# A change to a kernel

A Trainium2 kernel in raw Bass. Each change is traced through the code before it is run; then its result is given, and at the end why.

## The inputs

From the reference program:

~~~python
kernel_name = 'mk_decoder_postln_d4_seqx_r8_ed93b0'
~~~

The reference program's inputs, by name, type and shape:

~~~text
x: float32 [4, 512, 128]
ctx_768: float32 [4, 77, 96]
L0_attn_Wq: float32 [128, 128]
L0_attn_gq: float32 [128]
L0_attn_bq: float32 [128]
L0_attn_Wk: float32 [128, 128]
L0_attn_gk: float32 [128]
L0_attn_bk: float32 [128]
L0_attn_Wv: float32 [128, 128]
L0_attn_gv: float32 [128]
L0_attn_bv: float32 [128]
L0_attn_Wp: float32 [128, 128]
L0_attn_bp: float32 [128]
L0_xattn_Wq: float32 [128, 128]
L0_xattn_bq: float32 [128]
L0_xattn_Wkv: float32 [256, 96]
L0_xattn_bkv: float32 [256]
L0_xattn_Wo: float32 [128, 128]
L0_xattn_bo: float32 [128]
L0_ffn_ln1_weight: float32 [128]
L0_ffn_ln1_bias: float32 [128]
L0_ffn_ln2_weight: float32 [128]
L0_ffn_ln2_bias: float32 [128]
L0_ffn_qkv_weight: float32 [192, 128]
L0_ffn_proj_weight: float32 [128, 128]
L0_ffn_router_weight: float32 [8, 128]
L0_ffn_moe_w1: float32 [8, 128, 256]
L0_ffn_moe_w2: float32 [8, 256, 128]
L1_attn_Win: float32 [128, 128]
L1_attn_b_in: float32 [128]
L1_attn_Wg: float32 [128, 128]
L1_attn_bg: float32 [128]
L1_attn_Wout: float32 [128, 128]
L1_attn_bout: float32 [128]
L1_attn_convw: float32 [128, 3]
L1_attn_convb: float32 [128]
L1_attn_A: float32 [128, 16]
L1_attn_Wb: float32 [128, 16]
L1_attn_bb: float32 [16]
L1_attn_Wc: float32 [128, 16]
L1_attn_bc: float32 [16]
L1_attn_Wdt: float32 [128, 128]
L1_attn_bdt: float32 [128]
L1_xattn_Wq: float32 [128, 128]
L1_xattn_bq: float32 [128]
L1_xattn_Wk: float32 [96, 128]
L1_xattn_bk: float32 [128]
L1_xattn_Wv: float32 [96, 128]
L1_xattn_bv: float32 [128]
L1_xattn_Wo: float32 [128, 128]
L1_xattn_bo: float32 [128]
L1_ffn_ln1_w: float32 [128]
L1_ffn_ln2_w: float32 [128]
L1_ffn_wq: float32 [128, 128]
L1_ffn_wk: float32 [128, 128]
L1_ffn_wv: float32 [128, 128]
L1_ffn_wo: float32 [128, 128]
L1_ffn_gate_w: float32 [8, 128]
L1_ffn_w1: float32 [8, 256, 128]
L1_ffn_w2: float32 [8, 128, 256]
L1_ffn_w3: float32 [8, 256, 128]
L2_attn_w_qkv: float32 [128, 16, 192]
L2_attn_b_qkv: float32 [16, 192]
L2_attn_w_out: float32 [16, 64, 128]
L2_attn_b_out: float32 [128]
L2_xattn_Wq: float32 [128, 512]
L2_xattn_Wk: float32 [96, 512]
L2_xattn_Wv: float32 [96, 512]
L2_xattn_Wout: float32 [512, 128]
L2_xattn_bout: float32 [128]
L2_ffn_g1: float32 [128]
L2_ffn_g2: float32 [128]
L2_ffn_wq: float32 [128, 128]
L2_ffn_wk: float32 [128, 32]
L2_ffn_wv: float32 [128, 32]
L2_ffn_wo: float32 [128, 128]
L2_ffn_gate: float32 [128, 4]
L2_ffn_w1: float32 [4, 128, 384]
L2_ffn_w2: float32 [4, 384, 128]
L2_ffn_w3: float32 [4, 128, 384]
L3_attn_Wq: float32 [128, 128]
L3_attn_Wk: float32 [128, 128]
L3_attn_Wv: float32 [128, 128]
L3_attn_Wr: float32 [128, 128]
L3_xattn_Wq: float32 [128, 1024]
L3_xattn_Wk: float32 [96, 1024]
L3_xattn_Wv: float32 [96, 1024]
L3_xattn_Wo: float32 [1024, 128]
L3_xattn_bo: float32 [128]
L3_xattn_q_down: float32 [128, 32]
L3_xattn_q_up: float32 [32, 1024]
L3_xattn_q_alpha: float32 [1]
L3_xattn_k_down: float32 [96, 32]
L3_xattn_k_up: float32 [32, 1024]
L3_xattn_k_alpha: float32 [1]
L3_xattn_v_down: float32 [96, 32]
L3_xattn_v_up: float32 [32, 1024]
L3_xattn_v_alpha: float32 [1]
L3_xattn_o_down: float32 [1024, 32]
L3_xattn_o_up: float32 [32, 128]
L3_xattn_o_alpha: float32 [1]
L3_xattn_Wk_ipa: float32 [96, 1024]
L3_xattn_Wv_ipa: float32 [96, 1024]
L3_ffn_router_weight: float32 [16, 128]
L3_ffn_e_bias: float32 [16]
L3_ffn_gate_w: float32 [16, 64, 128]
L3_ffn_up_w: float32 [16, 64, 128]
L3_ffn_down_w: float32 [16, 128, 64]
L3_ffn_sh_gate_w: float32 [128, 128]
L3_ffn_sh_up_w: float32 [128, 128]
L3_ffn_sh_down_w: float32 [128, 128]
~~~

## The kernel

This version passes the check below. Parts that the changes do not touch are left out, as marked.

~~~python
import math
from contextlib import ExitStack, contextmanager
from dataclasses import dataclass
import numpy as np
import concourse.bass as bass
from concourse import mybir
F32 = mybir.dt.float32
BF16 = mybir.dt.bfloat16
ALU = mybir.AluOpType
ACT = mybir.ActivationFunctionType
AX = mybir.AxisListType
FIRST, LAST = 0, 12
B, N, D = 4, 512, 128
TOK = B * N
TILES = TOK // 128
QT = N // 128
CTX, CD = 77, 96
# ... lines 18 to 61 left out
def pieces(stage, a):
# ... lines 63 to 88 left out
    if stage == "L1_ffn":
        return dict(n1w=g("ln1_w").reshape(-1, 1), n2w=g("ln2_w").reshape(-1, 1),
                    wq=g("wq").T, wk=g("wk").T, wv=g("wv").T, wo=g("wo").T, router=g("gate_w").T,
                    w1=kv_cols(g("w1").transpose(0, 2, 1), 256), w3=kv_cols(g("w3").transpose(0, 2, 1), 256),
                    w2=rows_tiled(g("w2").transpose(0, 2, 1).reshape(-1, 128)))
# ... lines 94 to 105 left out
    if stage == "L2_ffn":
        cos, sin = rope_tables(8)
        return dict(n1w=g("g1").reshape(-1, 1), n2w=g("g2").reshape(-1, 1),
                    wq=g("wq"), wqt=half_turn(g("wq"), 8), wk=repeat_heads(g("wk")), wkt=repeat_heads(half_turn(g("wk"), 8)),
                    wv=g("wv"), wo=g("wo"),
                    router=g("gate"), w1=kv_cols(g("w1"), 384), w3=kv_cols(g("w3"), 384),
                    w2=rows_tiled(g("w2").reshape(-1, 128)), cos=cos, sin=sin)
# ... lines 113 to 124 left out
    gate, up = (g(n).reshape(8, 128, 128).transpose(2, 0, 1).reshape(128, 1024) for n in ("gate_w", "up_w"))
    return dict(router=g("router_weight").T, ebias=np.broadcast_to(g("e_bias"), (128, 16)),
                w1=np.concatenate([gate, g("sh_gate_w").T], 1), w3=np.concatenate([up, g("sh_up_w").T], 1),
                w2=np.concatenate([rows_tiled(g("down_w").transpose(0, 2, 1).reshape(1024, 128)), g("sh_down_w").T], 1))
# ... lines 129 to 143 left out
    before = np.broadcast_to((np.arange(16)[None, :] < np.arange(16)[:, None]).astype(np.float32).reshape(1, 256), (128, 256))
# ... lines 145 to 169 left out
def weights(k, i):
    where, tile = k.where[i], k.W[i % 2]
    get = {n: tile[0:r, c:c + w] for n, (r, c, w) in where.items()}
    def ready(eng):
        eng.wait_ge(k.w_loaded[i], 16)
# ... lines 175 to 188 left out
def normalise(k, i, src, dst, eps, rms=False, scale=None, shift=None, store=False, again=None, logits=None):
    nc = k.nc
    w, w_ready = weights(k, i)
    P = k.P
# ... lines 193 to 195 left out
    with ExitStack() as st, phase(k) as (block, s):
        sb = lambda n, *shape: st.enter_context(nc.sbuf_tensor(f"{n}_{k.serial}", [128, *shape], F32))
# ... lines 198 to 200 left out
        mul, add = (sb("mul", TILES), sb("add", TILES)) if again else (k.RS, nmr)
        turned_by_a = (0, 2)
        @block.sync
        def _(sp):
            if store:
                for c in QT_:
                    ts = slice(4 * c, 4 * c + 4)
                    sp.wait_ge(s("norm_v"), 2 * (c + 1))
                    sp.wait_ge(s("norm_a"), 2 * (c + 1))
                    sp.dma_start(k.out[:, ts, :], dst[:, ts, :]).then_inc(k.stored, 16)
                sp.wait_ge(k.stored, 64)
        def turned(eng, c):
            eng.wait_ge(s("turned"), c + 1)
            return k.XT[:, N * c:N * (c + 1)], P[:, c, :]
        @block.vector
        def _(v):
            n = [0]
            def step(ins):
                n[0] += 1
                ins.then_inc(s("small"), 1)
                v.wait_ge(s("small"), n[0])
# ... lines 222 to 230 left out
            def copy(c):
                o, i_ = turned(v, c)
                if scale is not None and shift is not None:
                    v.tensor_scalar(o, i_, w[scale], w[shift], ALU.mult, ALU.add).then_inc(s("xt_v"), 1)
                elif scale is not None:
                    v.tensor_scalar(o, i_, w[scale], None, ALU.mult).then_inc(s("xt_v"), 1)
# ... lines 237 to 267 left out
        def _(a):
            def apply(c):
                for t in on_a:
                    t += 4 * c
                    a.activation(dst[:, t, :], src[:, t, :], ACT.Identity, scale=mul[:, t:t + 1],
                                 bias=0.0 if rms else add[:, t:t + 1]).then_inc(s("norm_a"), 1)
            def copy(c):
                o, i_ = turned(a, c)
                a.activation(o, i_, ACT.Identity, scale=1.0 if scale is None else w[scale],
# ... lines 277 to 286 left out
            if not store and scale is not None:
# ... lines 288 to 297 left out
        def _(pe):
            if store:
                return
            for c in QT_:
                pe.wait_ge(s("norm_v"), 2 * (c + 1))
                pe.wait_ge(s("norm_a"), 2 * (c + 1))
                for t in QT_:
                    last = pe.transpose(P[:, c, 128 * t:128 * (t + 1)], dst[:, 4 * c + t, :], k.ident[:])
                last.then_inc(s("turned"), 1)
            if logits is None:
                return
            stage, width = logits
            wr, ready = weights(k, stage)
            ready(pe)
# ... lines 312 to 318 stand in the diff
def self_attention(k, i, causal, rope, vrep):
    nc, P = k.nc, k.P
    w, w_ready = weights(k, i)
    PAIRS, ROWS = NH // 2, 8 * len(PARTS)
    ITEMS, GROUPS = B * PAIRS, PAIRS // 2
    VH = NH // vrep
    SC = 8 ** -0.5
# ... lines 326 to 329 left out
    with ExitStack() as st, phase(k) as (block, s):
        sb = lambda n, *sh, dt=F32: st.enter_context(nc.sbuf_tensor(f"s{n}_{k.serial}", [128, *sh], dt))
        QA, KA = sb("qa", 2, PAIRS, N, dt=BF16), sb("ka", 2, PAIRS, N, dt=BF16)
        PT, VA = sb("pt", 3, 2, QT, N), sb("va", 2, QT, VH, 32)
        MB, MF = sb("mb", 2, QT, 128, dt=BF16), sb("mf", 2, QT, 2)
# ... lines 335 to 337 left out
        ZERO, ST = sb("zero", N, dt=BF16), sb("st", QT, 6)
# ... lines 339 to 364 left out
        for _, _, what, which in order:
# ... lines 366 to 371 left out
        def out_parts(eng, x, b):
            eng.wait_ge(s("cut_" + x), b + 1)
            eng.dma_start(scratch[x][128 * b:128 * (b + 1), :], PARTS_OF[:, "kq".index(x)].rearrange("p c n -> p (c n)")).then_inc(s("written_" + x), 16)
        def blank_rows(eng, b):
            eng.wait_ge(s("zero"), 1)
            for j in range(2):
                eng.dma_start(QA[64 * j + ROWS:64 * j + 64, b % 2], ZERO[0:64 - ROWS, :].unsqueeze(1).to_broadcast([64 - ROWS, PAIRS, N])).then_inc(
                    s(f"stack_q{b % 2}" if b else "early_q"), 16)
        def stacked(eng, x, b):
            y = "kq".index(x)
            eng.wait_ge(s("written_" + x), 16 * (b + 1))
            src = scratch[x][128 * b:128 * (b + 1), :].rearrange("(p j d) (c n) -> j c d p n", p=PAIRS, j=2, c=3)
            for first_, last_ in ((0, EARLY), (EARLY, PAIRS)) if b == 0 else ((0, PAIRS),):
                for j in range(2):
                    for c, pair in enumerate(PARTS):
                        eng.dma_start((KA, QA)[y][64 * j + 8 * c:64 * j + 8 * c + 8, b % 2, first_:last_], src[j, pair[1 - y], :, first_:last_]).then_inc(
                            s("early_" + x if b == 0 and first_ == 0 else f"stack_{x}{b % 2}"), 16)
        @block.sync
        def _(sp):
            blank_rows(sp, 0)
            blank_rows(sp, 1)
            out_parts(sp, "k", 0)
            sp.wait_ge(s("keys_ready"), 1)
            stacked(sp, "k", 0)
            for b in range(1, B):
                out_parts(sp, "k", b)
                if b == 1:
                    load_weights(k, i + 1)
                    sp.wait_ge(s("keys_ready"), 2)
                else:
                    sp.wait_ge(s("score_t"), QT * PAIRS * (b - 1))
                    blank_rows(sp, b)
                stacked(sp, "k", b)
                out_parts(sp, "q", b)
                stacked(sp, "q", b)
        @block.tensor
        def _(pe):
            w_ready(pe)
            taken = {"v": 0, "a": 0}
            def bank():
                for ch in "va":
                    if taken[ch]:
                        pe.wait_ge(s("out_" + ch), taken[ch])
# ... lines 415 to 510 left out
            def step(ins):
                own[0] += 1
                ins.then_inc(s("own"), 1)
                v.wait_ge(s("own"), own[0])
# ... lines 515 to 633 left out
        def _(g):
# ... lines 635 to 641 left out
            def step(ins):
                own[0] += 1
                ins.then_inc(s("own_g"), 1)
                g.wait_ge(s("own_g"), own[0])
# ... lines 646 to 657 left out
            def placed(n):
# ... lines 659 to 663 left out
                rows = MB[:, n % 2].rearrange("p t (j r) -> p t j r", j=2)
# ... lines 665 to 683 left out
def l2_attn(k, i):
    nc, P = k.nc, k.P
# ... lines 686 to 688 left out
    SC = 192 ** -0.5
    BANK_S, BANK_T, BANK_O, BANK_Y, BANK_P = 0, 2, 4, 6, 7
    start = [0, 128, 384, 768, 1280]
    with ExitStack() as st, phase(k) as (block, s):
        sb = lambda n, *sh: st.enter_context(nc.sbuf_tensor(f"d_{n}", [128, *sh], F32))
        BT = sb("bt", 4, 2, N)
        E, PT = sb("e", 2, 2, 1280), sb("pt", 2, 2, QT, N)
        QR, KR, RAW, MOVED = sb("qr", 2, N), sb("kr", 2, N), sb("raw", 2, 2, N), sb("moved", 2, 2, N)
        BY_COS, BY_SIN = sb("by_cos", 2, 2, N), sb("by_sin", 2, N)
        VP, OT = sb("vp", 3, QT, 128), sb("ot", 2, N)
        MN, SM, RC, CO = sb("mn", 2, QT, 2), sb("sm", 2, QT, 2), sb("rc", 2, QT, 2), sb("co", 128)
        ST = sb("st", QT, 6)
# ... lines 701 to 709 left out
        def _(sp):
            def distance(n):
                if n >= 4:
                    sp.wait_ge(s("biased"), 2 * QT * (n - 3))
                g = n % PAIRS
                sp.dma_start(BT[:, n % 4, :, :], k.alibi[:, 2 * g:2 * g + 2, :]).then_inc(s(f"bias_{n % 4}"), 16)
            for n in range(4):
                distance(n)
            load_weights(k, i + 1)
            for n in range(ITEMS):
                if 4 <= n + 1 < ITEMS:
                    distance(n + 1)
                for m in range(2):
                    sp.wait_ge(s("raw"), 2 * n + m + 1)
                    if n >= 2:
                        sp.wait_ge(s("by_sin"), 2 * (n - 2) + m + 1)
                    for r in range(4):
                        sp.dma_start(MOVED[32 * r:32 * r + 32, n % 2, m, :], RAW[32 * (r ^ 1):32 * (r ^ 1) + 32, n % 2, m, :]).then_inc(s(f"moved_{n % 2}{m}"), 16)
# ... lines 728 to 838 left out
                v.tensor_tensor(x, x, P[:, BANK_Y, :], ALU.add).then_inc(s("added"), 1)
# ... lines 840 to 904 left out
        def _(g):
            def rope(n, m):
                g.wait_ge(s("by_sin"), 2 * n + m + 1)
                if n >= 2:
                    g.wait_ge(s("score"), QT * (n - 1))
                g.tensor_tensor((QR, KR)[m][:, n % 2, :], BY_COS[:, n % 2, m, :], BY_SIN[:, m, :], ALU.add).then_inc(s("roped"), 1)
            def shares(n, j):
                u = QT - 1 - j
                g.wait_ge(s("recip"), QT * n + j + 1)
                for h in range(2):
                    e = piece(n, h, u)
                    last = g.tensor_tensor(e, e, RC[:, n % 2, u, h:h + 1].to_broadcast([128, 128 * (u + 1)]), ALU.mult)
                last.then_inc(s("shares"), 1)
            for n in range(ITEMS + 3):
                for j in range(QT):
                    if j % 2 == 1 and 0 <= n - 1 < ITEMS:
                        rope(n - 1, j // 2)
                    if j >= 1 and 0 <= n - 2 < ITEMS:
                        shares(n - 2, j - 1)
                    if j == 0 and 0 <= n - 3 < ITEMS:
                        shares(n - 3, QT - 1)
def merge_low_rank(k, i):
    w, w_ready = weights(k, i)
    P = k.P
    with k.nc.sbuf_tensor("al", [128, 4], F32) as al, phase(k) as (block, s):
        @block.tensor
        def _(pe):
            w_ready(pe)
            for c in range(8):
                last = pe.matmul(P[:, c // 4, 128 * (c % 4):128 * (c % 4 + 1)], w["ups"][0:RANK, 128 * c:128 * (c + 1)], w["downs"][0:RANK, :],
                                 start=True, stop=True)
                if c % 4 == 3:
                    last.then_inc(s("product"), 1)
            for n in (1, 2):
                r = slice(RANK * n, RANK * (n + 1))
                for u in range(2):
                    pe.matmul(P[0:CD, 2 * n + u, :], w["downs"][r, 0:CD], w["ups"][r, 512 * u:512 * (u + 1)],
                              start=True, stop=True).then_inc(s("product"), 1)
            for c in range(8):
                last = pe.matmul(P[:, 6 + c // 4, 128 * (c % 4):128 * (c % 4 + 1)], w["odt"][:, 128 * c:128 * (c + 1)], w["ou"],
                                 start=True, stop=True)
                if c % 4 == 3:
                    last.then_inc(s("product"), 1)
        @block.vector
        def _(v):
            w_ready(v)
            v.tensor_scalar(al[:], w["alpha"], 1.0 / RANK, None, ALU.mult).then_inc(s("al"), 1)
            v.wait_ge(s("al"), 1)
            for n in range(8):
                name, rows = (("wqt", 128), ("wk", CD), ("wv", CD), ("wo", 128))[n // 2]
                v.wait_ge(s("product"), n + 1)
                d = w[name][0:rows, 512 * (n % 2):512 * (n % 2 + 1)]
                v.scalar_tensor_tensor(d, P[0:rows, n, :], al[0:rows, n // 2:n // 2 + 1], d, ALU.mult, ALU.add)
@dataclass(frozen=True)
class Context:
# ... lines 960 to 967 left out
    def per(self):
        return 16 // self.heads
    @property
    def units(self):
# ... lines 972 to 978 left out
def context_attention(k, i, c):
    nc, P = k.nc, k.P
    w, w_ready = weights(k, i)
    U, UB, H, SC = c.units, c.in_batch, c.heads, c.dh ** -0.5
# ... lines 983 to 1004 left out
    with ExitStack() as st, phase(k) as (block, s):
        sb = lambda n, *sh: st.enter_context(nc.sbuf_tensor(f"x{n}_{k.serial}", [128, *sh], F32))
        ED = 3 if c.narrow else 2
        E, PT, VP = sb("e", ED, 16, CTX), sb("pt", 2, 10, 128), sb("vp", 2, 10, 128)
        PN = E if c.narrow else sb("pn", ED, 16 * CTX)
        ST = sb("st", c.per, 6)
        MX, SM, RC = (sb(n, 2, len(c.segs), 16) for n in ("mx", "sm", "rc"))
        if c.narrow:
            KT, VT = sb("kt", B * CTX), sb("vt", B * CTX)
            KB, VB, QB = sb("kb", 2, 4, CTX), sb("vb", 2, 16, CTX), sb("qb", 2, N)
        else:
            KT, VT = sb("kt", c.pairs, B * CTX), sb("vt", c.pairs, B * CTX)
# ... lines 1017 to 1019 left out
        outs = ["k"] if c.narrow else [f"k{p}" for p in range(c.pairs)]
        outs += [o.replace("k", "v") for o in outs]
        def turned(e, n):
            t, a, rows, _ = chunks[n]
# ... lines 1024 to 1030 left out
        def _(sp):
            load_weights(k, i + 1)
        @block.tensor
        def _(pe):
            w_ready(pe)
            for n, o in enumerate(outs):
# ... lines 1037 to 1040 left out
                dst = P[:, 4 + n % 4, 0:B * CTX]
# ... lines 1042 to 1077 left out
            def scores(n):
# ... lines 1079 to 1083 left out
                for f in range(2):
                    if n:
                        pe.wait_ge(s("sub"), 2 * (n - 1) + f + 1)
                    for m in (2 * f, 2 * f + 1):
                        t, h0 = n * c.per + 4 * m // H, 4 * m % H
                        if c.narrow:
                            rows = slice(32 * m, 32 * m + 32)
# ... lines 1091 to 1103 left out
            def result(n):
# ... lines 1105 to 1109 left out
                for t in range(c.per):
                    mine = [m for m, ch in enumerate(chunks) if ch[0] == t]
# ... lines 1112 to 1130 left out
        def prepared(eng, n, o):
            kind, p = o[0], int(o[1:] or 0)
            eng.wait_ge(s("prep"), n + 1)
            dst = KT if kind == "k" else VT
            return dst[:] if c.narrow else dst[:, p, :], P[:, 4 + n % 4, 0:B * CTX], w["b" + kind] if c.narrow else None
        @block.scalar
        def _(a):
# ... lines 1138 to 1145 left out
            def keys(b):
# ... lines 1147 to 1154 left out
                else:
                    a.activation(KP[:, b % 2, :].rearrange("p (u j) -> p u j", u=2), P[:, 4:6, 0:4 * CTX], ACT.Copy).then_inc(s("t_free"), 1)
# ... lines 1157 to 1180 left out
            def exponentials(n):
                for f in range(2):
                    a.wait_ge(s("sub"), 2 * n + f + 1)
                    e = E[:, n % ED, 8 * f:8 * f + 8, :].rearrange("p h j -> p (h j)")
                    a.activation(e, e, ACT.Exp, scale=SC).then_inc(s("exp"), 1)
# ... lines 1186 to 1199 left out
        def _(v):
            w_ready(v)
            v.tensor_tensor(k.X[:], k.X[:], w["bo"].unsqueeze(1).to_broadcast([128, TILES, D]), ALU.add).then_inc(s("biased"), 1)
            for n, o in enumerate(outs):
                if n % 2 == 1:
                    d, src, bias = prepared(v, n, o)
                    if bias is None:
                        v.tensor_copy(d, src).then_inc(s("prep_v"), 1)
                    else:
                        v.tensor_scalar(d, src, bias, None, ALU.add).then_inc(s("prep_v"), 1)
# ... lines 1210 to 1231 left out
            def sums(n, f):
                e = E[:, n % ED, 8 * f:8 * f + 8, :]
                v.wait_ge(s("exp"), 2 * n + f + 1)
                for g, (k0, k1) in enumerate(c.segs):
                    v.tensor_reduce(SM[:, n % 2, g, 8 * f:8 * f + 8], e[:, :, k0:k1], AX.X, ALU.add).then_inc(s("sum"), 1)
                ns[0] += len(c.segs)
            def add(n):
# ... lines 1239 to 1242 left out
                v.tensor_tensor(x, x, P[:, 7, 0:128 * c.per], ALU.add).then_inc(s("added"), 1)
                v.wait_ge(s("added"), n + 1)
                row_means(k, v, s, ST, k.X, range(c.per * n, c.per * (n + 1)), c.per * (n + 1))
            for n in range(U + LAG_X):
                if 0 <= n - LAG_X < U:
                    add(n - LAG_X)
                if n < U:
# ... lines 1250 to 1253 left out
                    v.wait_ge(s("sum"), ns[0])
# ... lines 1255 to 1258 left out
        def _(g):
# ... lines 1260 to 1263 left out
            def spread(dst, src, b, c0, n, done):
                heads = w["heads"][:, c0:c0 + n].unsqueeze(2).to_broadcast([128, n, CTX])
                g.tensor_tensor(dst[:, b % 2], src[:, CTX * b:CTX * (b + 1)].unsqueeze(1).to_broadcast([128, n, CTX]), heads, ALU.mult).then_inc(done, 1)
            def build_keys(b):
                if b >= 2:
                    if c.narrow:
                        g.wait_ge(s("s_full"), 2 * UB * (b - 1))
                    else:
                        g.wait_ge(s("t_full"), at[f"keys {b - 2}"] + 1)
                if c.narrow:
                    spread(KB, KT, b, NH, 4, s("built_k"))
                    return
                for f in range(2):
                    last = g.tensor_scalar(KB[:, b % 2, :, CTX * f:CTX * (f + 1)], KT[:, :, CTX * b:CTX * (b + 1)], w["heads"][:, f:f + 1], None, ALU.mult)
                last.then_inc(s("built_k"), 1)
            def build_values(b):
                if b >= 2:
                    g.wait_ge(s("t_full"), at[f"values {b - 2}"] + 1)
                if c.narrow:
                    spread(VB, VT, b, 0, NH, s("built_v"))
                    return
                vt = VT[:, :, CTX * b:CTX * (b + 1)]
                vl = VL[:, b % 2].rearrange("p (u j) -> p u j", j=step)
                for f in range(2):
                    half = w["heads"][:, f:f + 1]
                    g.tensor_scalar(VM[:, b % 2, :, 64 * f:64 * f + 64], vt[:, :, 0:64], half, None, ALU.mult)
                    last = g.tensor_scalar(vl[:, :, LEFT * f:LEFT * (f + 1)], vt[:, :, 64:CTX], half, None, ALU.mult)
                last.then_inc(s("built_v"), 1)
            def shares(n):
                g.wait_ge(s("recip"), n + 1)
                over = lambda m, n_: RC[:, n % 2, m].unsqueeze(2).to_broadcast([128, 16, n_])
                e = E[:, n % ED]
                if c.narrow:
                    g.tensor_tensor(e, e, over(0, CTX), ALU.mult).then_inc(s("shares"), 1)
                    return
                if n >= ED:
                    g.wait_ge(s("t_full"), at[f"turn {n - ED}"] + 1)
                p = PN[:, n % ED]
                g.tensor_tensor(p[:, 0:1024].rearrange("p (h j) -> p h j", j=64), e[:, :, 0:64], over(0, 64), ALU.mult)
                rest = p[:, 1024:].rearrange("p (h j) -> p h j", j=LEFT)
                for m, (k0, k1) in enumerate(c.segs):
# ... lines 1305 to 1315 stand in the diff
                shares(n)
                if n % UB == 1 and 0 < n // UB < B - 1:
                    build_values(n // UB + 1)
def l0_attn(k, i):
    nc, P = k.nc, k.P
    w, w_ready = weights(k, i)
    with ExitStack() as st, phase(k) as (block, s):
        sb = lambda n, sh: st.enter_context(nc.sbuf_tensor(n, sh, F32))
        S = [sb(f"l0_{n}", [128, TOK]) for n in "qkv"]
        VT, G, M = sb("l0_vt", [128, TILES, 128]), sb("l0_g", [128, B, 128]), sb("l0_m", [128, B, 128])
        stats, mv, col = sb("l0_st", [128, 3, 4, 6]), sb("l0_mv", [128, 3, 2]), sb("l0_col", [128, 3, 6])
        ST = sb("l0_rows", [128, QT, 6])
        bank0 = (0, 4, 0)
        @block.sync
        def _(sp):
            load_weights(k, i + 1)
        @block.tensor
        def _(pe):
            w_ready(pe)
            for j, n in enumerate(("wq", "wk", "wv")):
                if j == 2:
                    pe.wait_ge(s("sig"), 4)
                for c in range(4):
                    pe.matmul(P[:, bank0[j] + c, :], w[n], k.XT[:, N * c:N * (c + 1)], start=True, stop=True).then_inc(s("proj"), 1)
# ... lines 1340 to 1362 left out
        def _(v):
# ... lines 1364 to 1394 left out
            for b in range(B):
                v.wait_ge(s("y"), b + 1)
                x = k.X[:, QT * b:QT * (b + 1), :].rearrange("p t d -> p (t d)")
                v.tensor_tensor(x, x, P[:, 4 + b, :], ALU.add).then_inc(s("added"), 1)
                v.wait_ge(s("added"), b + 1)
                row_means(k, v, s, ST, k.X, range(QT * b, QT * (b + 1)), QT * (b + 1))
        @block.scalar
        def _(a):
            for j in range(3):
                a.wait_ge(s("inv"), j + 1)
                a.activation(col[:, j, 2:3], col[:, j, 1:2], ACT.Sqrt).then_inc(s("root"), 1)
                a.wait_ge(s("affine"), j + 1)
                for c in range(4):
                    a.activation(S[j][:, N * c:N * (c + 1)], P[:, bank0[j] + c, :], ACT.Sigmoid, scale=col[:, j, 3:4],
                                 bias=col[:, j, 5:6]).then_inc(s("sig"), 1)
            a.activation(k.warm[:], k.ones[0:1, 0:1], ACT.Sqrt)
def l0_ffn_attention(k, i):
    nc, P = k.nc, k.P
# ... lines 1413 to 1415 left out
    with ExitStack() as st, phase(k) as (block, s):
        sb = lambda n, sh: st.enter_context(nc.sbuf_tensor(n, sh, F32))
        QKV = sb("f_qkv", [128, 2, B, 384])
        PR, SC, RD = sb("f_pr", [128, len(pairs), 128]), sb("f_sc", [128, 2, len(pairs), NH]), sb("f_rd", [128, B, NH])
        ST = sb("f_st", [128, QT, 6])
        MX, O, OT = sb("f_mx", [128, B, NH]), sb("f_o", [128, 2, B, 128]), sb("f_ot", [128, 2, N])
        @block.sync
        def _(sp):
            load_weights(k, i + 1)
        @block.tensor
        def _(pe):
            w_ready(pe)
            def qkv(r):
                if r >= 1:
                    pe.wait_ge(s("qkv_copied"), 4 * r)
                for q in range(B):
                    t = QT * q + r
                    pe.matmul(P[:, q, 0:384], k.XT[:, 128 * t:128 * (t + 1)], w["wqkv"], start=True, stop=True).then_inc(s("qkv"), 1)
            qkv(0)
            qkv(1)
            for r in range(QT):
# ... lines 1437 to 1443 left out
                if r >= 1:
                    pe.wait_ge(s("added"), r)
# ... lines 1446 to 1449 left out
        def _(a):
            def copies(r):
                if r >= 2:
                    a.wait_ge(s("o"), r - 1)
                for q in range(B):
                    a.wait_ge(s("qkv"), 4 * r + q + 1)
                    a.activation(QKV[:, r % 2, q, :], P[:, q, 0:384], ACT.Copy).then_inc(s("qkv_copied"), 1)
            def exponentials(r):
                a.wait_ge(s("shifted"), r + 1)
                a.activation(SC[:, r % 2], SC[:, r % 2], ACT.Exp, scale=8 ** -0.5).then_inc(s("exp"), 1)
            def out_turned(r):
                a.wait_ge(s("ot"), r + 1)
                a.activation(OT[:, r % 2, :], P[:, 4, :], ACT.Copy).then_inc(s("ot_copied"), 1)
# ... lines 1463 to 1480 left out
            def step(ins):
                n[0] += 1
                ins.then_inc(s("step"), 1)
                v.wait_ge(s("step"), n[0])
# ... lines 1485 to 1528 left out
                v.tensor_tensor(tiles(k.Hs), tiles(k.X), P[:, 5, :].rearrange("p (q d) -> p q d", d=128), ALU.add).then_inc(s("added"), 1)
# ... lines 1530 to 1543 left out
def l1_attn(k, i):
    nc, P = k.nc, k.P
# ... lines 1546 to 1550 left out
    with ExitStack() as st, phase(k) as (block, s):
        sb = lambda n, *sh: st.enter_context(nc.sbuf_tensor(f"m_{n}", [128, *sh], F32))
        XC, CV, XS, Z = sb("xc", B, N + 2), sb("cv", 2, 2, N), sb("xs", B, N), sb("z", B, N)
        AB, RE, DT, DTX = sb("ab", B, N), sb("re", B, N), sb("dt", B, N), sb("dtx", B, N)
        BE, BX, H, HC = sb("be", 2, N), sb("bx", 2, N), sb("h", 2, N), sb("hc", 2, N)
        YZ, ST = sb("yz", 2, N), sb("st", QT, 6)
# ... lines 1557 to 1561 left out
        def _(sp):
            load_weights(k, i + 1)
        @block.tensor
        def _(pe):
# ... lines 1566 to 1581 left out
            def rows(b):
# ... lines 1583 to 1609 left out
            def out(b):
                pe.wait_ge(s("yz"), b + 1)
                for t in range(QT):
                    last = pe.matmul(P[:, BANK_Y + b % 2, 128 * t:128 * (t + 1)], YZ[:, b % 2, 128 * t:128 * (t + 1)], w["wout"], start=True, stop=True)
                last.then_inc(s("out_full"), 1)
# ... lines 1615 to 1695 left out
        def _(g):
            for e in (0, N + 1):
                last = g.memset(XC[:, :, e:e + 1], 0.0)
            last.then_inc(s("edges"), 1)
            w_ready(g)
            g.tensor_tensor(k.X[:], k.X[:], w["bout"].unsqueeze(1).to_broadcast([128, TILES, D]), ALU.add).then_inc(s("offset"), 1)
            def delta(b):
                g.wait_ge(s("re"), b + 1)
                g.wait_ge(s("ab"), 2 * b + 2)
                g.tensor_tensor(DT[:, b, :], RE[:, b, :], AB[:, b, :], ALU.add).then_inc(s("dt"), 1)
                g.wait_ge(s("dt"), b + 1)
                g.tensor_tensor(DTX[:, b, :], DT[:, b, :], XS[:, b, :], ALU.mult).then_inc(s("dtx"), 1)
            for b in range(B):
                delta(b)
            g.wait_ge(s("dtx"), B)
            for m in range(ALLS):
                g.wait_ge(s("be"), m + 1)
                if m >= 2:
                    g.wait_ge(s("scan"), m - 1)
                g.tensor_tensor(BX[:, m % 2, :], BE[:, m % 2, :], DTX[:, m // NS, :], ALU.mult).then_inc(s("bx"), 1)
        @block.vector
        def _(v):
# ... lines 1718 to 1722 left out
            def step(ins):
                own[0] += 1
                ins.then_inc(s("own"), 1)
                v.wait_ge(s("own"), own[0])
# ... lines 1727 to 1737 left out
            def rows(b):
# ... lines 1739 to 1753 left out
            def out(m):
                v.wait_ge(s("c_full"), m + 1)
                v.wait_ge(s("scan"), m + 1)
                if m >= 2:
                    v.wait_ge(s("summed"), m - 1)
                v.scalar_tensor_tensor(HC[:, m % 2, :], P[:, BANK_C + m % 2, :], w["bc"][:, m % NS:m % NS + 1], H[:, m % 2, :],
                                       ALU.add, ALU.mult).then_inc(s("hc"), 1)
            def gated(b):
# ... lines 1762 to 1765 left out
            def add(b):
# ... lines 1767 to 1769 left out
                v.tensor_tensor(x, x, P[:, BANK_Y + b % 2, :], ALU.add).then_inc(s("added"), 1)
                v.wait_ge(s("added"), b + 1)
# ... lines 1772 to 1791 left out
def l3_attn(k, i):
    nc, P = k.nc, k.P
    w, w_ready = weights(k, i)
    SC = 128 ** -0.5
    with ExitStack() as st, phase(k) as (block, s):
        sb = lambda n, sh: st.enter_context(nc.sbuf_tensor(n, sh, F32))
        PK, E, WT = (sb(f"a_{n}", [128, B, QT, 128]) for n in ("pk", "e", "wt"))
        ST = sb("a_st", [128, QT, 6])
# ... lines 1800 to 1802 left out
        def _(sp):
            load_weights(k, i + 1)
        @block.tensor
        def _(pe):
# ... lines 1807 to 1822 left out
            for b in range(B):
                pe.wait_ge(s("wr"), b + 1)
# ... lines 1825 to 1831 left out
        def _(a):
            for n in range(2 * B):
                a.wait_ge(s("shifted"), n + 1)
                a.activation(E[:, n % B, :, :], E[:, n % B, :, :], ACT.Exp, scale=SC).then_inc(s("exp"), 1)
            a.activation(k.warm[:], k.ones[0:1, 0:1], ACT.Sqrt)
        @block.vector
        def _(v):
            w_ready(v)
            own = [0]
            def step(ins):
                own[0] += 1
                ins.then_inc(s("step"), 1)
                v.wait_ge(s("step"), own[0])
            over = lambda c: c.unsqueeze(2).to_broadcast([128, QT, 128])
            for j in range(2):
                for b in range(B):
# ... lines 1848 to 1858 left out
                    v.tensor_tensor(E[:, b, :, :], x, over(MX[:, j, b, :]), ALU.add).then_inc(s("shifted"), 1)
                for b in range(B):
                    x = P[:, b, :].rearrange("p (t d) -> p t d", d=128) if j == 0 else PK[:, b, :, :]
                    v.wait_ge(s("exp"), B * j + b + 1)
                    step(v.tensor_reduce(SM[:, j, b, :], E[:, b, :, :], AX.X, ALU.add))
                    step(v.reciprocal(SM[:, j, b, :], SM[:, j, b, :]))
                    step(v.tensor_tensor(WT[:, b, :, :], x, over(SM[:, j, b, :]), ALU.mult))
                    v.tensor_tensor(WT[:, b, :, :], WT[:, b, :, :], E[:, b, :, :], ALU.mult).then_inc(s("weighted"), 1)
            for b in range(B):
                v.wait_ge(s("gk"), b + 1)
                step(v.tensor_copy(GK[:, b:b + 1], P[:, b, 128:129]))
                v.tensor_scalar(WR[:, b, :], w["wr"], GK[:, b:b + 1], None, ALU.mult).then_inc(s("wr"), 1)
# ... lines 1871 to 1873 left out
            for b in range(B):
                v.wait_ge(s("y"), b + 1)
                x = k.X[:, QT * b:QT * (b + 1), :].rearrange("p t d -> p (t d)")
                v.tensor_tensor(x, x, P[:, 4 + b, :], ALU.add).then_inc(s("added"), 1)
                v.wait_ge(s("added"), b + 1)
                row_means(k, v, s, ST, k.X, range(QT * b, QT * (b + 1)), QT * (b + 1))
def experts(k, i, units, gated, func, E, mode, ahead, steps, hidden_in=None):
    nc, P = k.nc, k.P
    w, w_ready = weights(k, i)
    U, nb = len(units), len(units[0][0])
    RING, ALL_U = ahead + 1, 4 * len(units)
    n_up, n_out = [0], [0]
# ... lines 1886 to 1891 stand in the diff
        HT, SG, ST = sb("h", RING, nb, N), sb("g", 2, N), sb("st", 4, 6)
# ... lines 1893 to 1898 stand in the diff
        def _(pe):
            w_ready(pe)
            def up(q):
                x = k.XT[:, N * (q // U):N * (q // U + 1)]
                for f, col in enumerate(units[q % U][0]):
                    j = n_up[q] + f
                    if j >= 2:
                        pe.wait_ge(s("act"), j - 1)
                    pe.matmul(P[:, PG + j % 2, :], w["w1"][:, col:col + 128], x, start=True, stop=True).then_inc(s("gate"), 1)
                    if gated:
                        if j >= 2:
                            pe.wait_ge(s("hidden"), j - 1)
                        pe.matmul(P[:, PU + j % 2, :], w["w3"][:, col:col + 128], x, start=True, stop=True).then_inc(s("up"), 1)
            def down(q):
# ... lines 1913 to 1930 stand in the diff
        @block.scalar
# ... lines 1932 to 1937 stand in the diff
                for f in range(len(units[q % U][0])):
                    j = n_up[q] + f
                    a.wait_ge(s("gate"), j + 1)
# ... lines 1941 to 1946 stand in the diff
            blocks = [(q, f) for q in range(ALL_U) for f in range(len(units[q % U][0]))]
            own, made = [0], [0]
            def hidden():
                j = made[0]
                q, f = blocks[j]
                made[0] += 1
                slot_free(v, q)
                v.wait_ge(s("act"), j + 1)
                v.wait_ge(s("up"), j + 1)
                v.tensor_tensor(HT[:, q % RING, f, :], SG[:, j % 2, :], P[:, PU + j % 2, :], ALU.mult).then_inc(s("hidden"), 1)
            def step(ins):
                own[0] += 1
                ins.then_inc(s("step"), 1)
                if gated and own[0] % steps == 0 and made[0] < n_up[ahead]:
                    hidden()
                v.wait_ge(s("step"), own[0])
# ... lines 1963 to 1990 left out
                v.tensor_tensor(t2, xj, xi, ALU.is_gt)
                step(v.tensor_tensor(t1, xj, xi, ALU.is_ge))
                step(v.tensor_tensor(t1, t1, earlier, ALU.mult))
                step(v.tensor_tensor(t1, t1, t2, ALU.max))
                step(v.tensor_reduce(out, t1, AX.X, ALU.add))
                step(v.tensor_scalar(out, out, top - 0.5, None, ALU.is_lt))
# ... lines 1997 to 2003 stand in the diff
                    w_ready(v)
                    step(v.tensor_tensor(L[:], SCO[:], w["ebias"].unsqueeze(1).to_broadcast([128, TILES, E]), ALU.add))
                    x4 = L[:].rearrange("p t (g e) -> p (t g) e", e=4)
                    sel4 = SEL[:].rearrange("p t (g e) -> p (t g) e", e=4)
                    choose(x4, TILES * 4, 4, 2, sel4)
                    step(v.tensor_tensor(sel4, sel4, x4, ALU.mult))
                    step(v.tensor_reduce(GS[:].rearrange("p t g -> p (t g)"), sel4, AX.X, ALU.add))
                    choose(GS[:], TILES, 4, 2, GM[:])
                    step(v.tensor_tensor(x4, x4, GM[:].rearrange("p t g -> p (t g)").unsqueeze(2).to_broadcast([128, TILES * 4, 4]), ALU.mult))
                    choose(L[:], TILES, E, 4, SEL[:])
                    step(v.tensor_tensor(SEL[:], SEL[:], SCO[:], ALU.mult))
                    step(v.tensor_reduce(c1[:, :, 0], SEL[:], AX.X, ALU.add))
# ... lines 2016 to 2022 stand in the diff
                v.wait_ge(s("exp"), 1)
                if mode == "plain":
                    step(v.tensor_reduce(c1[:, :, 0], SCO[:], AX.X, ALU.add))
                    choose(SCO[:], TILES, E, 2, SEL[:])
                    step(v.tensor_tensor(SEL[:], SEL[:], SCO[:], ALU.mult))
                else:
                    v.wait_ge(s("shifted"), 1)
                    choose(L[:], TILES, E, 2, SEL[:])
                    step(v.tensor_tensor(SEL[:], SEL[:], SCO[:], ALU.mult))
                    step(v.tensor_reduce(c1[:, :, 0], SEL[:], AX.X, ALU.add))
                step(v.reciprocal(c2[:], c1[:]))
# ... lines 2034 to 2063 stand in the diff
    return [([128 * (blocks * e + f) for f in range(blocks)],
             [(e, [(f, ALL, w["w2"][:, 128 * (blocks * e + f):128 * (blocks * e + f + 1)]) for f in range(blocks)])]) for e in range(n)]
def l3_units(k, i):
    w, _ = weights(k, i)
    units = [([128 * p], [(2 * p + h, [(0, slice(64 * h, 64 * h + 64), w["w2"][64 * h:64 * h + 64, 128 * p:128 * (p + 1)])]) for h in range(2)])
             for p in range(8)]
    return units + [([1024], [(None, [(0, ALL, w["w2"][:, 1024:1152])])])]
def begin(k, i):
    nc, P = k.nc, k.P
    with phase(k) as (block, s):
        @block.sync
        def _(sp):
            sp.dma_start(k.X[:], k.x_in).then_inc(s("x"), 16)
            load_weights(k, i)
        @block.scalar
        def _(a):
            a.dma_start(k.cst[:], k.const_in).then_inc(s("const"), 16)
            a.dma_start(k.CT[:], k.ctx_in).then_inc(s("ctx"), 16)
            a.wait_ge(s("ctx"), 16)
        @block.gpsimd
        def _(g):
            g.memset(k.ones[:], 1.0)
        @block.tensor
        def _(pe):
            pe.wait_ge(s("x"), 16)
            pe.wait_ge(s("const"), 16)
            for c in range(4):
                for t in range(4):
                    last = pe.transpose(P[:, c, 128 * t:128 * (t + 1)], k.X[:, 4 * c + t, :], k.ident[:])
                last.then_inc(s("turned"), 1)
        @block.vector
        def _(v):
            v.wait_ge(s("const"), 16)
            v.tensor_copy(k.identb[:], k.ident[:])
            for c in range(4):
                v.wait_ge(s("turned"), c + 1)
                v.tensor_copy(k.XT[:, N * c:N * (c + 1)], P[:, c, :])
def build(nc, x, const, ctx, alibi, wd, where, out):
    k = Ctx()
    k.nc, k.x_in, k.const_in, k.ctx_in, k.alibi, k.wd, k.where, k.out, k.serial = nc, x, const, ctx, alibi, wd, where, out, 0
    sb = lambda n, sh, dt=F32: nc.alloc_sbuf_tensor(n, sh, dt)
    k.X, k.XT = sb("X", [128, TILES, D]), sb("XT", [128, TOK])
    k.W = [sb(f"W{n}", [128, max([w.shape[1] for j, w in enumerate(wd) if j % 2 == n])]) for n in range(2)]
    k.CT = sb("CT", [CD, 3, B * CTX])
    k.cst = sb("cst", [128, 529])
    k.ident, k.before = k.cst[:, 0:128], k.cst[:, 256:512].rearrange("p (i j) -> p i j", j=16)
# ... lines 2110 to 2113 left out
    k.P = nc.alloc_psum_tensor("P", [128, 8, 512], F32)
    k.pool, k.phases = [[nc.alloc_semaphore(f"count{j}_{n}") for n in range(40)] for j in range(2)], 0
# ... lines 2116 to 2118 left out
    for i in range(FIRST, LAST):
        with ExitStack() as st:
            if STAGES[i] in ("L0_ffn", "L1_ffn", "L2_ffn"):
                k.Hs = st.enter_context(nc.sbuf_tensor(f"Hs{i}", [128, TILES, D], F32))
            if "ffn" in STAGES[i]:
                k.WE = st.enter_context(nc.sbuf_tensor(f"WE{i}", [128, TILES, 16], F32))
# ... lines 2125 to 2127 left out
def run_stage(k, i, name):
# ... lines 2129 to 2133 left out
    elif name == "L0_ffn":
        with nc.sbuf_tensor("NX0", [128, TILES, D], F32) as nx:
# ... lines 2136 to 2143 left out
    elif name == "L1_ffn":
        with nc.sbuf_tensor("NX1", [128, TILES, D], F32) as nx:
            normalise(k, i, k.X, nx, 1e-5, scale="n1w", again=1e-5)
        self_attention(k, i, causal=False, rope=False, vrep=1)
        with nc.sbuf_tensor("NX2", [128, TILES, D], F32) as nx:
# ... lines 2149 to 2154 left out
    elif name == "L2_ffn":
        eps = 1.1920928955078125e-07
        with nc.sbuf_tensor("NX3", [128, TILES, D], F32) as nx:
            normalise(k, i, k.X, nx, 1e-5, scale="n1w", again=eps)
        self_attention(k, i, causal=True, rope=True, vrep=4)
        with nc.sbuf_tensor("NX4", [128, TILES, D], F32) as nx:
# ... lines 2161 to 2195 left out
~~~

## The check

Each version is built for the chip and then run in the instruction-level simulator with its race detector on. The run must end, and the outputs must be finite and agree with the reference within bounds. A version can fail by a data race, a semaphore race, a deadlock, NaN or inf, wrong values, a read of memory that it has not written, or a refusal by the build. The simulator fills memory that was never written with NaN and refuses most reads of bytes that still belong to an earlier tile. The race detector takes semaphore waits and drains, with what follows from them, as order. Queue order serves between TensorE's matmuls and transposes, except in the row-tile case below; on another engine it does not order a compute instruction's write after an earlier compute instruction's read, whatever the distance. It also counts as data races, when nothing orders them, two engines on one PSUM bank and 32-partition quadrant, reads included; two matmuls from different row tiles of one tiling mode into one bank and quadrant; and two Pool instructions in which different Q7 cores both read or both write the same 16 partitions, the cores being counted from each operand's start partition. A wait on an engine's compute instruction covers its earlier compute instructions. Most reads of SBUF or PSUM bytes last written under another tensor's name are refused, padding included.

## Change 1, to the kernel above

~~~diff
--- before.py
+++ after.py
@@ -312,7 +312,7 @@
             for c in QT_:
                 pe.wait_ge(s("xt_a" if c in turned_by_a else "xt_v"), c // 2 + 1)
                 for t in range(4 * c, 4 * c + 4):
-                    pe.matmul(P[:, 7, width * t:width * (t + 1)], k.XT[:, 128 * t:128 * (t + 1)], wr["router"], start=True, stop=True)
+                    pe.matmul(P[:, 6, width * t:width * (t + 1)], k.XT[:, 128 * t:128 * (t + 1)], wr["router"], start=True, stop=True)
 def own_rows(k, g, s):
     for t in range(TILES):
         g.tensor_scalar(k.X[:, t, :], k.X[:, t, :], k.MV[:, t, 0:1], k.RS[:, t:t + 1], ALU.subtract, ALU.mult).then_inc(s("x"), 1)
@@ -1305,11 +1305,16 @@
                     k0 = max(k0, 64)
                     last = g.tensor_tensor(rest[:, :, k0 - 64:k1 - 64], e[:, :, k0:k1], over(m, k1 - k0), ALU.mult)
                 last.then_inc(s("shares"), 1)
-            g.wait_ge(s("prep_a"), len(outs) // 2)
-            g.wait_ge(s("prep_v"), len(outs) // 2)
-            for b in range(2):
-                build_keys(b)
-                build_values(b)
+            of_keys = len(outs) // 2
+            g.wait_ge(s("prep_a"), (of_keys + 1) // 2)
+            if of_keys > 1:
+                g.wait_ge(s("prep_v"), of_keys // 2)
+            build_keys(0)
+            g.wait_ge(s("prep_a"), of_keys)
+            g.wait_ge(s("prep_v"), of_keys)
+            build_values(0)
+            build_keys(1)
+            build_values(1)
             for n in range(U):
                 if n % UB == 0 and 0 < n // UB < B - 1:
                     build_keys(n // UB + 1)
@@ -1886,6 +1891,11 @@
     for q in range(ALL_U):
         n_up.append(n_up[-1] + len(units[q % U][0]))
         n_out.append(n_out[-1] + len(units[q % U][1]))
+    behind = [0] * (ahead + 1) + [min(q, -(-(q - ahead + 1) * (ALL_U - 1) // (ALL_U - ahead))) for q in range(ahead, ALL_U - 1)] + [ALL_U]
+    second = [m == 1 for q in range(ALL_U) for m in range(len(units[q % U][1]))]
+    shared = any(second)
+    def taken(eng, j):
+        eng.wait_ge(s("scaled" if second[j] else "added"), second[:j + 1].count(second[j]))
     k.serial += 1
     with ExitStack() as st, phase(k) as (block, s):
         sb = lambda n, *sh: st.enter_context(nc.sbuf_tensor(f"e_{n}_{k.serial}", [128, *sh], F32))
@@ -1893,6 +1903,7 @@
         L, SCO, SEL = sb("l", TILES, E), sb("sco", TILES, E), sb("sel", TILES, E)
         c1, c2, T1, T2 = sb("c1", TILES, 1), sb("c2", TILES, 1), sb("t1", 1024), sb("t2", 1024)
         GS, GM = sb("gs", TILES, 4), sb("gm", TILES, 4)
+        SUM2, SCALED = (sb("sum2", 2, N), sb("scaled", 2, N)) if shared else (None, None)
         WE = k.WE[:, :, 0:E]
         PG, PU, PY = 0, 2, 4
         @block.tensor
@@ -1913,18 +1924,22 @@
                 pe.wait_ge(s("hidden") if gated else s("act"), n_up[q + 1])
                 for m, (_, parts) in enumerate(units[q % U][1]):
                     j = n_out[q] + m
-                    if j >= 2:
-                        pe.wait_ge(s("added"), j - 1)
+                    if j >= 4:
+                        taken(pe, j - 4)
+                    elif j == 2:
+                        pe.wait_ge(s("shifted"), 1)
                     for t in range(4):
                         for n, (blk, rows, w2) in enumerate(parts):
-                            last = pe.matmul(P[:, PY + j % 2, 128 * t:128 * (t + 1)], HT[rows, q % RING, blk, 128 * t:128 * (t + 1)], w2,
+                            last = pe.matmul(P[:, PY + j % 4, 128 * t:128 * (t + 1)], HT[rows, q % RING, blk, 128 * t:128 * (t + 1)], w2,
                                              start=n == 0, stop=n == len(parts) - 1)
                     last.then_inc(s("y"), 1)
-            for q in range(ALL_U + ahead):
-                if q < ALL_U:
-                    up(q)
-                if q >= ahead:
-                    down(q - ahead)
+            for q in range(ALL_U):
+                up(q)
+                for d in range(behind[q], behind[q + 1]):
+                    down(d)
+        per_chunk = sum(second) // 4
+        def sums_before(n):
+            return n - (n + per_chunk - 1) // per_chunk if per_chunk else 0
         def slot_free(eng, q):
             if q >= RING:
                 eng.wait_ge(s("y"), n_out[q - RING + 1])
@@ -1932,6 +1947,19 @@
         def _(a):
             a.wait_ge(s("shifted"), 1)
             a.activation(SCO[:], L[:], ACT.Sigmoid if mode == "groups" else ACT.Exp).then_inc(s("exp"), 1)
+            def scaled(q):
+                c, j, n = q // U, n_out[q] + 1, second[:n_out[q] + 1].count(True)
+                if q == 0:
+                    a.wait_ge(s("chosen"), 1)
+                a.wait_ge(s("y"), j + 1)
+                if q % U == 0 and c >= 2:
+                    a.wait_ge(s("both"), c - 1)
+                elif q % U and n >= 2:
+                    a.wait_ge(s("sum2"), sums_before(n - 1))
+                for t in range(4):
+                    dst = SUM2[:, c % 2, 128 * t:128 * (t + 1)] if q % U == 0 else SCALED[:, n % 2, 128 * t:128 * (t + 1)]
+                    last = a.activation(dst, P[:, PY + j % 4, 128 * t:128 * (t + 1)], ACT.Copy, scale=k.WE[:, 4 * c + t, units[q % U][1][1][0]:units[q % U][1][1][0] + 1])
+                last.then_inc(s("scaled"), 1)
             for q in range(ALL_U):
                 if not gated:
                     slot_free(a, q)
@@ -1941,6 +1969,9 @@
                     if gated and j >= 2:
                         a.wait_ge(s("hidden"), j - 1)
                     a.activation(SG[:, j % 2, :] if gated else HT[:, q % RING, f, :], P[:, PG + j % 2, :], func).then_inc(s("act"), 1)
+                for d in range(behind[q], behind[q + 1]):
+                    if len(units[d % U][1]) == 2:
+                        scaled(d)
             a.activation(k.warm[:], k.ones[0:1, 0:1], ACT.Sqrt)
         @block.vector
         def _(v):
@@ -1997,7 +2028,7 @@
             def per(c, n=E):
                 return c.to_broadcast([128, TILES, n])
             def routed():
-                lg = P[:, 7, 0:TILES * E].rearrange("p (t e) -> p t e", e=E)
+                lg = P[:, 6, 0:TILES * E].rearrange("p (t e) -> p t e", e=E)
                 if mode == "groups":
                     v.tensor_copy(L[:], lg).then_inc(s("shifted"), 1)
                     v.wait_ge(s("exp"), 1)
@@ -2016,7 +2047,8 @@
                     step(v.tensor_scalar(c1[:], c1[:], 1e-20, None, ALU.add))
                     step(v.reciprocal(c1[:], c1[:]))
                     step(v.tensor_scalar(c1[:], c1[:], 2.5, None, ALU.mult))
-                    step(v.tensor_tensor(WE, SEL[:], per(c1[:]), ALU.mult))
+                    v.tensor_tensor(WE, SEL[:], per(c1[:]), ALU.mult).then_inc(s("chosen"), 1)
+                    v.wait_ge(s("chosen"), 1)
                     return
                 step(v.tensor_reduce(c1[:, :, 0], lg, AX.X, ALU.max))
                 v.tensor_tensor(L[:], lg, per(c1[:]), ALU.subtract).then_inc(s("shifted"), 1)
@@ -2034,30 +2066,50 @@
                 step(v.tensor_tensor(WE, SEL[:], per(c2[:]), ALU.mult))
             def out(q):
                 c = q // U
-                for m, (e, _) in enumerate(units[q % U][1]):
-                    j = n_out[q] + m
+                for e, _ in units[q % U][1][0:1]:
+                    j = n_out[q]
+                    mine = second[:j].count(False)
                     v.wait_ge(s("y"), j + 1)
-                    if j:
-                        v.wait_ge(s("added"), j)
+                    if mine:
+                        v.wait_ge(s("added"), mine)
                     for t in range(4):
                         x = k.X[:, 4 * c + t, :]
-                        y = P[:, PY + j % 2, 128 * t:128 * (t + 1)]
+                        y = P[:, PY + j % 4, 128 * t:128 * (t + 1)]
                         if e is None:
                             last = v.tensor_tensor(x, x, y, ALU.add)
                         else:
                             last = v.scalar_tensor_tensor(x, y, k.WE[:, 4 * c + t, e:e + 1], x, ALU.mult, ALU.add)
                     last.then_inc(s("added"), 1)
                 if q % U == U - 1:
-                    v.wait_ge(s("added"), n_out[q + 1])
+                    v.wait_ge(s("added"), second[:n_out[q + 1]].count(False))
+                    if shared:
+                        x = k.X[:, 4 * c:4 * c + 4, :].rearrange("p t d -> p (t d)")
+                        v.wait_ge(s("sum2"), (c + 1) * (per_chunk - 1))
+                        v.tensor_tensor(x, x, SUM2[:, c % 2, :], ALU.add).then_inc(s("both"), 1)
+                        v.wait_ge(s("both"), c + 1)
                     row_means(k, v, s, ST, k.X, range(4 * c, 4 * c + 4), 4 * (c + 1))
             routed()
             if hidden_in is not None:
                 step(v.tensor_tensor(k.X[:], k.X[:], hidden_in[:], ALU.add))
-            for q in range(ALL_U + ahead):
-                while gated and q < ALL_U and made[0] < n_up[q + 1]:
+            for q in range(ALL_U):
+                while gated and made[0] < n_up[q + 1]:
                     hidden()
-                if q >= ahead:
-                    out(q - ahead)
+                for d in range(behind[q], behind[q + 1]):
+                    out(d)
+        @block.gpsimd
+        def _(g):
+            n = 0
+            for q in range(ALL_U if shared else 0):
+                c = q // U
+                if len(units[q % U][1]) < 2:
+                    continue
+                n += 1
+                if q % U == 0:
+                    continue
+                g.wait_ge(s("scaled"), n)
+                if q % U > 1:
+                    g.wait_ge(s("sum2"), sums_before(n - 1))
+                g.tensor_tensor(SUM2[:, c % 2, :], SUM2[:, c % 2, :], SCALED[:, (n - 1) % 2, :], ALU.add).then_inc(s("sum2"), 1)
 ALL = slice(0, 128)
 def expert_units(k, i, n, blocks):
     w, _ = weights(k, i)
~~~

### Trace

1. The hunks, in order.
- `normalise`: router logits go from bank 7 to bank 6.
- `context_attention`, Pool: `prep_a` and `prep_v` are split into a wait for keys and a wait for everything.
- `experts`: new `behind`, `second`, `shared`, `taken`.
- New SBUF `SUM2` and `SCALED` (2×512 fp32 each), only when `shared`.
- `down`: output banks `PY + j % 4` (4 to 7), with waits `taken(j-4)` and `shifted`. The PE loop follows `behind`.
- ScalarE: `scaled(q)` reads odd-expert outputs and increments `scaled`.
- `routed`: logits come from bank 6, and `chosen` replaces one `step`.
- VectorE: `out` handles only the first output, then adds `SUM2` and increments `both`.
- Pool: a new block sums `SCALED` into `SUM2` and increments `sum2`.

2. Logits bank. The writer is `P[:, 6, width * t:...]`; the reader is `lg = P[:, 6, 0:TILES * E]`. With E=16 that is 256 columns, one bank. The transposes in `normalise` use banks 0 to 3. In `experts`, `PG` is 0–1, `PU` is 2–3, and bank 6 is first overwritten at j=2, after `pe.wait_ge(s("shifted"), 1)`. In groups mode `shifted` sits on `tensor_copy(L, lg)`. Otherwise it sits on the subtract, after the max reduce has been waited on through `step`. No printed reader of `lg` comes later. j=3 uses bank 7, which has no earlier user in the phase.

3. Context keys. Even `outs` go to ScalarE and odd ones to VectorE, as `if n % 2 == 1` shows for VectorE. Narrow: `outs` is k, v, so `of_keys`=1. The first wait is `prep_a` ≥ 1, which is KT; then `prep_a` and `prep_v` ≥ 1 cover VT. With two pairs, keys are n=0,1: `prep_a` ≥ 1 and `prep_v` ≥ 1, exactly both; then 2 and 2. With three pairs, keys n=0,1,2 need 2 and 1, which is what `(3+1)//2` and `3//2` give. `build_keys(0)` reads only KT and `heads`. Order and counts of `built_k` and `built_v` are unchanged. The ScalarE half of the preparation is left out.

4. `behind`. Its length is (ahead+1) + (ALL_U−1−ahead) + 1 = ALL_U+1. As an illustration take ALL_U=36, ahead=4 (the real value is left out). Entries 0 to 4 are 0; entry 5 is min(4, ceil(35/32)) = 2; entry 6 is min(5, ceil(70/32)) = 3; entry 35 is min(34, ceil(1085/32)) = 34; entry 36 is 36. Every d appears once, in order. Except on the last trip d ≤ q−1; the last runs 34 and 35 after `up(35)`.

5. Can the ring deadlock? `hidden` for unit q needs `y` ≥ `n_out[q-RING+1]`, so it is enough that down(q−ahead−1) precedes `up(q)` on PE. For ahead ≥ 1 the ratio (ALL_U−1)/(ALL_U−ahead) is at least 1, so `behind[q]` ≥ q−ahead: that down is already issued. Inside `up(q)`, the waits on `act` and `hidden` at j−1 name block j−2, whose slot is equally free. ScalarE performs act(q) before `scaled(d)`, and VectorE performs hidden(q) before `out(d)`, over the same ranges. PE, ScalarE and VectorE therefore visit (q, d) in one common order, and no wait points to a later item. An ungated stage takes `slot_free(a, q)` and has the same bound.

6. Output banks. In L3, U=9: eight units with two outputs and one with one, so `second` has 17 entries per chunk, 8 true. Bank 4+j%4 was last used by j−4. `taken(pe, j-4)` waits on `added` or `scaled` for that item's rank in its own kind.
- j=4: `added` ≥ 1. j=5: `scaled` ≥ 1.
- j=17 (chunk 1, first): j−4=13 is a second, rank 7, so `scaled` ≥ 7.
- j=20: j−4=16 is the lone last output of chunk 0, `added` ≥ 9.
VectorE increments `added` once per unit and ScalarE increments `scaled` once per pair unit, in this order. In other stages `second` is all false, so the wait is `added` ≥ j−3, which is right. The two readers never share a bank at one j, and a refill waits for its reader.

7. ScalarE `scaled`. It waits `y` ≥ j+1 for j=`n_out[q]+1`, the second output. The scale is `k.WE[..., e:e+1]`, a [128,1] operand, which the Trainium skill allows for ACTIVATE beside a PSUM input; the destination is SBUF fp32. `k.WE` is written by VectorE with `chosen`, waited at q=0 and inherited by later queue items. `chosen` is incremented only in groups mode. `shared` is true only for units with two outputs, and only `l3_units` builds those; the call that pairs it with a mode is left out, while `ebias` with 16 experts fits the groups branch. The removed `step` also drops one `own` increment and one chance to call `hidden`; both are counted locally, and the later `while` makes up any block.

8. `SCALED` slots. Here n is zero-based, the count of earlier seconds. q=1: n=1, slot 1, fresh. q=2: n=2, slot 0, wait `sum2` ≥ sums_before(1)=0; slot 0 was never written because n=0 went to `SUM2`. q=3: n=3, slot 1, wait sums_before(2)=1, which is Pool's read of n=1. Chunk 1, u=1: n=9, slot 1, wait sums_before(8)=7, covering n=7. u=2: n=10, slot 0, wait sums_before(9)=7, covering its last user n=6. Pool's n is one larger and reads `(n - 1) % 2`, the same slot.

9. `SUM2`. Chunk c uses slot c%2. At u=0 ScalarE writes all 512 columns. Pool at u=1 waits `scaled` ≥ 8c+2, which covers that earlier write. At u>1 it waits `sum2` ≥ 7c+u−1, all its previous sums, so the read-modify-write chain is ordered by waits. VectorE waits `sum2` ≥ 7(c+1), reads, and increments `both`. ScalarE at c=2 waits `both` ≥ 1 and at c=3 `both` ≥ 2, before reusing slots. Pool touches only SBUF, on all 128 partitions.

10. VectorE `out`. The final wait is `added` ≥ 9(c+1), so all X updates precede `tensor_tensor(x, x, SUM2)`; `both` ≥ c+1 then precedes `row_means`. Can that wait stall? d=8's out needs scaled(7), earlier in ScalarE's order after act of at most the same q, whose hidden is already made. The chunk-2 wait on `both` needs only chunk 0's out. The values are the same sum in another order.

11. Space and names. `SUM2` and `SCALED` add 8 KiB in the L3 phase alone; no total can be formed. L3 has one block per unit and no `Hs`. New semaphore names are four. The Pool block is empty when not `shared`, as the PE body is when `store` returns.

12. Forecast. No printed line leaves an access unordered or a wait without its increment. The riskiest new access is ScalarE reusing a `SCALED` slot while Pool may still read it; `a.wait_ge(s("sum2"), sums_before(n - 1))` closes it. Bank 6 reuse is closed by `shifted`. What remains is in the left-out call sites. A pass is expected.

Verdict before the run: it passes the check (chance of passing: 88 in 100).

### Result

The version passed the check. It also gave the right result on a Trainium2 chip.

## Why change 1 passed

A near version read memory that it had not written, or went out of bounds:

~~~text
RuntimeError: Attempt to read data for sbuf tensor e_scaled_24 (id: 273) accessed memory that's potentially conflicting with
  - xvt_22 (line 1006, 
~~~

From that version to this one (the hunks that bear on the fault; 8 others are left out):

~~~diff
--- before.py
+++ after.py
@@ -1952,10 +1959,10 @@
                 for t in range(4):
                     dst = SUM2[:, c % 2, 128 * t:128 * (t + 1)] if q % U == 0 else SCALED[:, n % 2, 128 * t:128 * (t + 1)]
-                    last = a.activation(dst, P[:, PY + j % 2, 128 * t:128 * (t + 1)], ACT.Copy, scale=k.WE[:, 4 * c + t, units[q % U][1][1][0]:units[q % U][1][1][0] + 1])
+                    last = a.activation(dst, P[:, PY + j % 4, 128 * t:128 * (t + 1)], ACT.Copy, scale=k.WE[:, 4 * c + t, units[q % U][1][1][0]:units[q % U][1][1][0] + 1])
                 last.then_inc(s("scaled"), 1)
-            for q in range(ALL_U + ahead):
-                if not gated and q < ALL_U:
+            for q in range(ALL_U):
+                if not gated:
                     slot_free(a, q)
-                for f in range(len(units[q % U][0]) if q < ALL_U else 0):
+                for f in range(len(units[q % U][0])):
                     j = n_up[q] + f
                     a.wait_ge(s("gate"), j + 1)
@@ -2102,5 +2110,5 @@
                 if q % U > 1:
                     g.wait_ge(s("sum2"), sums_before(n - 1))
-                g.tensor_tensor(SUM2[:, c % 2, :], SUM2[:, c % 2, :], SCALED[:, n % 2, :], ALU.add).then_inc(s("sum2"), 1)
+                g.tensor_tensor(SUM2[:, c % 2, :], SUM2[:, c % 2, :], SCALED[:, (n - 1) % 2, :], ALU.add).then_inc(s("sum2"), 1)
 ALL = slice(0, 128)
 def expert_units(k, i, n, blocks):
~~~

The weakest place is the slot agreement between ScalarE and Pool in `SCALED`. ScalarE counts from zero, `n = second[:n_out[q] + 1].count(True)`, and writes `SCALED[:, n % 2, ...]`. Pool executes `n += 1` before it reads, so its n is one larger, and `SCALED[:, (n - 1) % 2, :]` names the same slot.

On the first sum, q=1, ScalarE has n=1 and fills slot 1. Pool has n=2, waits `scaled` ≥ 2 and reads slot (2−1)%2 = 1.

The near version read `SCALED[:, n % 2, :]`, which is slot 0. The q=0 result went to `SUM2`, so slot 0 is first written at q=2, and Pool's wait does not ask for that write. The bytes still carried an earlier tensor's name. The message says so: a read of `e_scaled_24` conflicts with `xvt_22`. It does not name the reading instruction; that it is this first Pool sum is likely, since Pool's add is the only printed reader of `SCALED`.

The deciding rule is the check's, shown by the message: most reads of bytes last written under another tensor's name are refused, and this one was. The slot arithmetic comes from the code. What the near version would compute on a chip is not run; this version gave the right result there.

The trace in hindsight. Step 8 decided it: "Pool's n is one larger and reads `(n - 1) % 2`, the same slot" is exactly the near version's missing correction. Recounted: `sums_before` of 1, 2, 8, 9 gives 0, 1, 7, 7; j=13 is second number 7; j=16 is first number 9; `behind` at 5, 6, 35, 36 with the assumed ahead=4 gives 2, 3, 34, 36.

Step 12 called ScalarE's slot reuse the riskiest access; the near run broke on the slot index instead, which step 8 had closed. Steps 3, 4 and 7 rested on left-out lines: the ScalarE preparation, the real `ahead`, and the call pairing `l3_units` with a mode. Step 11 could form no space total. The pass settles those for the simulator, and the chip run gave a right result.

To carry over. When one engine fills a two-slot buffer and another drains it, compute both slot indices for the first item from each side's own counter, checking whether it is incremented before or after use and whether an item bypasses the buffer.
